# A change to a kernel

A Trainium2 kernel in Tile for eight cores. Each change is traced through the code before it is run; then its result is given, and at the end why.

## The inputs

From the reference program:

~~~python
kernel_name = 'mk_vit_tower_d1_tok_img1024_r4_a5fa00'
~~~

The reference program's inputs, by name, type and shape, before any split over the cores:

~~~text
x: bfloat16 [32, 3, 96, 96]
L0_tok_W: bfloat16 [256, 768]
L0_tok_b: bfloat16 [256]
L0_tok_pos_embd: bfloat16 [1, 36, 256]
L0_attn_wq: bfloat16 [1024, 256]
L0_attn_wk: bfloat16 [256, 256]
L0_attn_wv: bfloat16 [256, 256]
L0_attn_wo: bfloat16 [256, 1024]
L0_attn_q_norm_w: bfloat16 [64]
L0_attn_k_norm_w: bfloat16 [64]
L0_ffn_w_q: bfloat16 [256, 2048]
L0_ffn_bn_gamma: bfloat16 [2048]
L0_ffn_bn_beta: bfloat16 [2048]
L0_ffn_keys: bfloat16 [8, 64, 2, 128]
L0_ffn_down_embed: bfloat16 [4096, 256]
L0_ffn_up_embed: bfloat16 [4096, 256]
~~~

## The kernel

This version passes the check below.

~~~python
import concourse.bass as bass
import concourse.tile as tile
from concourse import mybir
F32 = mybir.dt.float32
BF = mybir.dt.bfloat16
U32 = mybir.dt.uint32
I32 = mybir.dt.int32
ALU = mybir.AluOpType
ACT = mybir.ActivationFunctionType
AX = mybir.AxisListType
def input_shard_spec():
    return {"x": (("core_a", "core_b", "hbm"), None, None, None)}
def kernel(tc, ins, outs):
    nc = tc.nc
    out = outs[0]
    ins = {k: v[tuple(slice(None) for _ in v.shape)] for k, v in ins.items()}
    out = out[:, :, :]
    with (
        tc.sbuf_pool(name="cst", bufs=1) as cst,
        tc.sbuf_pool(name="wrk", bufs=1) as wrk,
        tc.psum_pool(name="ps", bufs=5) as ps,
        tc.psum_pool(name="pt", bufs=2) as pt,
        tc.psum_pool(name="pw", bufs=1) as pw,
    ):
        def mm():
            return ps.tile([128, 512], F32, name="mm")
        def trp():
            return pt.tile([128, 8, 128], BF, name="tr")
        wz = cst.tile([128, 512], BF, name="wz")
        nc.vector.memset(wz[:], 0.0)
        wps = pw.tile([128, 512], F32, name="wps")
        def warm(n, cols=512):
            for _ in range(n):
                nc.tensor.matmul(wps[0:64, 0:cols], lhsT=wz[:, 0:64], rhs=wz[:, 0:cols], start=True, stop=True, skip_group_check=True)
        def fill(x, n, cols=512):
            with tc.issue_after(x.ins):
                warm(n, cols)
        warm(9)
        xs = cst.tile([128, 4, 6, 96], BF, name="xs")
        wt = cst.tile([128, 1792], BF, name="wt")
        nc.vector.memset(xs[32:64], 0.0)
        nc.vector.memset(wt[:, 1536:1792], 0.0)
        posb = cst.tile([72, 256], BF, name="posb")
        bb = cst.tile([72, 256], BF, name="bb")
        wqT = cst.tile([128, 2, 1024], BF, name="wqT")
        wkT = cst.tile([128, 2, 256], BF, name="wkT")
        wvT = cst.tile([128, 2, 256], BF, name="wvT")
        woT = cst.tile([128, 8, 256], BF, name="woT")
        kT = cst.tile([128, 2, 512], BF, name="kT")
        dT = cst.tile([128, 2, 4096], BF, name="dT")
        wfq = cst.tile([128, 2, 2048], BF, name="wfq")
        up = cst.tile([128, 32, 256], BF, name="up")
        gb = cst.tile([34, 128], BF, name="gb")
        ident = cst.tile([128, 128], BF, name="ident")
        nc.gpsimd.memset(ident[:], 1.0)
        nc.gpsimd.affine_select(out=ident[:], in_=ident[:], compare_op=ALU.is_equal, fill=0.0,
                                base=0, pattern=[[-1, 128]], channel_multiplier=1)
        nc.sync.dma_start(out=wt[:, 0:1536].rearrange("p (c k) -> p c k", c=2), in_=ins["L0_tok_W"].rearrange("(c p) k -> p c k", p=128))
        x = ins["x"]
        for b in range(4):
            for c in range(3):
                src = x[b, c].rearrange("(hp py) w -> py hp w", py=16)
                (nc.sync if b < 2 else nc.gpsimd).dma_start(out=xs[16 * c:16 * c + 16, b], in_=src)
        pe = ins["L0_tok_pos_embd"][0]
        nc.sync.dma_start(out=posb[0:36], in_=pe)
        nc.sync.dma_start(out=posb[36:72], in_=pe)
        nc.sync.dma_start(out=bb[:], in_=ins["L0_tok_b"].unsqueeze(0).to_broadcast([72, 256]))
        nc.sync.dma_start_transpose(out=wkT[:], in_=ins["L0_attn_wk"])
        nc.sync.dma_start_transpose(out=wqT[:], in_=ins["L0_attn_wq"])
        nc.sync.dma_start_transpose(out=wvT[:], in_=ins["L0_attn_wv"])
        nc.sync.dma_start_transpose(out=woT[:], in_=ins["L0_attn_wo"])
        nc.sync.dma_start_transpose(out=kT[:], in_=ins["L0_ffn_keys"].rearrange("h k p d -> (h k) (p d)"))
        nc.gpsimd.dma_start(out=gb[0:16], in_=ins["L0_ffn_bn_gamma"].rearrange("(c p) -> c p", p=128))
        nc.gpsimd.dma_start(out=gb[16:32], in_=ins["L0_ffn_bn_beta"].rearrange("(c p) -> c p", p=128))
        for i, nm in enumerate(("L0_attn_q_norm_w", "L0_attn_k_norm_w")):
            nc.gpsimd.dma_start(out=gb[32 + i:33 + i].rearrange("o (r d) -> o r d", r=2),
                                in_=ins[nm].unsqueeze(0).unsqueeze(1).to_broadcast([1, 2, 64]))
        bone1 = cst.tile([128, 128], BF, name="bone1")
        nc.gpsimd.memset(bone1[:], 0.0)
        nc.gpsimd.memset(bone1[0:64, 0:64], 1.0)
        nc.gpsimd.memset(bone1[64:128, 64:128], 1.0)
        epsq = cst.tile([128, 1], F32, name="epsq")
        nc.vector.memset(epsq[:], 0.01)
        epsl = cst.tile([128, 1], F32, name="epsl")
        nc.vector.memset(epsl[:], 1e-5)
        one = cst.tile([128, 1], F32, name="one")
        nc.vector.memset(one[:], 1.0)
        nc.scalar.preload_act_table_set("natural_log_exp_and_others")
        ev_i = [0]
        def evac(dst, src):
            ev_i[0] += 1
            if ev_i[0] % 2:
                nc.vector.tensor_copy(out=dst, in_=src)
            else:
                nc.scalar.copy(out=dst, in_=src)
        wT = cst.tile([128, 8, 256], BF, name="wT")
        for qt in range(2):
            t = trp()
            for j in range(4):
                for eh in range(2):
                    for ph in range(2):
                        o = 768 * eh + 8 * ph + 4 * qt + j
                        lm = nc.tensor.transpose(t[64 * ph:64 * ph + 64, 2 * j + eh, :], wt[:, o:o + 1009:16], ident[:])
            evac(wT[:, 4 * qt:4 * qt + 4, :].rearrange("p a (b c) -> p (a b) c", b=2), t[:])
        fill(lm, 6)
        xf = xs[:].rearrange("p b h w -> p (b h w)")
        for tt in range(2):
            n = 1152 - (8 if tt else 0)
            nc.vector.tensor_copy(out=xf[64:128, 1152 * tt:1152 * tt + n], in_=xf[0:64, 1152 * tt + 8:1152 * tt + 8 + n])
        pb = wrk.tile([72, 256], F32, name="pb")
        nc.gpsimd.tensor_tensor(out=pb[:], in0=posb[:], in1=bb[:], op=ALU.add)
        h1 = wrk.tile([72, 2, 256], F32, name="h1")
        for tt in range(2):
            hp_ = mm()
            for px in range(8):
                lhs = xs[:].rearrange("p b hp (wp x) -> p (b hp) wp x", x=16)[:, 12 * tt:12 * tt + 12, :, px]
                lm = nc.tensor.matmul(hp_[0:72, 0:256], lhsT=lhs, rhs=wT[:, px, :], start=(px == 0), stop=(px == 7))
            nc.vector.tensor_tensor(out=h1[:, tt], in0=hp_[0:72, 0:256], in1=pb[:], op=ALU.add)
        fill(lm, 10)
        xnp = wrk.tile([128, 2, 4, 64], BF, name="xnp")
        nc.vector.memset(xnp[:], 0.0)
        qz = wrk.tile([128, 8, 4, 64], BF, name="qz")
        nc.vector.memset(qz[:], 0.0)
        kbd = wrk.tile([128, 2, 4, 2, 36], BF, name="kbd")
        nc.vector.memset(kbd[:], 0.0)
        vbd = wrk.tile([128, 4, 2, 2, 64], BF, name="vbd")
        nc.vector.memset(vbd[:], 0.0)
        pz = wrk.tile([128, 2, 16, 64], BF, name="pz")
        nc.vector.memset(pz[:], 0.0)
        rel = cst.tile([128, 36], F32, name="rel")
        for a in range(2):
            r = rel[64 * a:64 * a + 64]
            nc.gpsimd.iota(r, pattern=[[1, 36]], base=0, channel_multiplier=-1,
                           allow_small_or_imprecise_dtypes=True)
            nc.gpsimd.affine_select(out=r, in_=r, compare_op=ALU.is_ge, fill=-1e30,
                                    base=0, pattern=[[-1, 36]], channel_multiplier=1)
            nc.gpsimd.affine_select(out=r, in_=r, compare_op=ALU.is_ge, fill=-1e30,
                                    base=16, pattern=[[1, 36]], channel_multiplier=-1)
        bias = cst.tile([128, 16, 36], BF, name="bias")
        for h in range(16):
            nc.gpsimd.tensor_scalar(out=bias[:, h, :], in0=rel[:], scalar1=float(2.0 ** (-0.5 * (h + 1))),
                                    scalar2=None, op0=ALU.mult)
        iok = cst.tile([128, 64], U32, name="iok")
        nc.gpsimd.iota(iok[:].bitcast(I32), pattern=[[1, 64]], base=0, channel_multiplier=0)
        nc.gpsimd.dma_start(out=wfq[:], in_=ins["L0_ffn_w_q"].rearrange("(c p) k -> p c k", p=128))
        nc.sync.dma_start_transpose(out=dT[:], in_=ins["L0_ffn_down_embed"])
        nc.sync.dma_start(out=up[:], in_=ins["L0_ffn_up_embed"].rearrange("(u v) d -> u v d", v=32))
        hmask = cst.tile([128, 8], BF, name="hmask")
        nc.gpsimd.memset(hmask[:], 1.0)
        nc.gpsimd.affine_select(out=hmask[:], in_=hmask[:], compare_op=ALU.is_ge, fill=0.0,
                                base=0, pattern=[[-16, 8]], channel_multiplier=1)
        nc.gpsimd.affine_select(out=hmask[:], in_=hmask[:], compare_op=ALU.is_ge, fill=0.0,
                                base=15, pattern=[[16, 8]], channel_multiplier=-1)
        selr = cst.tile([128, 16], BF, name="selr")
        nc.vector.tensor_reduce(out=selr[:], in_=ident[:].rearrange("p (h t) -> p t h", t=16), axis=AX.X, op=ALU.max)
        def layernorm(src, dst, nm, tt):
            st = wrk.tile([72, 6], F32, name=nm + "st%d" % tt)
            mv = wrk.tile([72, 2], F32, name=nm + "mv%d" % tt)
            rs = wrk.tile([72, 1], F32, name=nm + "rs%d" % tt)
            nc.vector.bn_stats(out=st[:], in_=src[:, tt, :])
            nc.vector.bn_aggr(out=mv[:], in_=st[:])
            nc.scalar.activation(out=rs[:], in_=mv[:, 1:2], func=ACT.Ln, bias=epsl[0:72])
            nc.scalar.activation(out=rs[:], in_=rs[:], func=ACT.Exp, scale=-0.5)
            nc.vector.tensor_scalar(out=dst[:, tt, :], in0=src[:, tt, :], scalar1=mv[:, 0:1],
                                    scalar2=rs[:], op0=ALU.subtract, op1=ALU.mult)
        NS = 12
        io8 = cst.tile([128, 8, 72], BF, name="io8")
        nc.gpsimd.iota(io8[:], pattern=[[1, 8], [0, 72]], base=0, channel_multiplier=0, allow_small_or_imprecise_dtypes=True)
        io16 = cst.tile([128, 16, 72], BF, name="io16")
        nc.gpsimd.iota(io16[:], pattern=[[1, 16], [0, 72]], base=0, channel_multiplier=0, allow_small_or_imprecise_dtypes=True)
        iov = cst.tile([128, 64, NS], BF, name="iov")
        for a in range(2):
            li = nc.gpsimd.iota(iov[64 * a:64 * a + 64], pattern=[[1, 64], [0, NS]], base=-32 * a, channel_multiplier=0,
                           allow_small_or_imprecise_dtypes=True)
        sta = wrk.tile([128, 8, 32], F32, name="sta")
        with tc.issue_after(li.ins):
            nc.gpsimd.memset(sta[:], 0.0)
        xn = wrk.tile([72, 2, 256], BF, name="xn")
        for tt in range(2):
            layernorm(h1, xn, "l1", tt)
            t = trp()
            for kt in range(2):
                nc.tensor.transpose(t[:, kt, 0:72], xn[:, tt, 128 * kt:128 * kt + 128], ident[0:72, 0:72])
            nc.vector.tensor_copy(out=xnp[:, :, 2 * tt:2 * tt + 2, 0:36],
                                  in_=t[:, 0:2, 0:72].rearrange("p k (h q) -> p k h q", h=2))
        gbT = cst.tile([128, 34], F32, name="gbT")
        t = trp()
        nc.tensor.transpose(t[:, 0, 0:34], gb[:], ident[0:34, 0:34])
        nc.vector.tensor_copy(out=gbT[:], in_=t[:, 0, 0:34])
        ksc = cst.tile([128, 1], F32, name="ksc")
        nc.vector.scalar_tensor_tensor(out=ksc[:], in0=gbT[:, 32:33], scalar=0.125, in1=gbT[:, 33:34],
                                       op0=ALU.mult, op1=ALU.mult)
        xr = [xnp[:, kt, :, 0:36] for kt in range(2)]
        ssel = cst.tile([128, 200], BF, name="ssel")
        nc.vector.memset(ssel[:], 0.0)
        nc.vector.memset(ssel[0:64, 0:199:22], 1.0 / 64)
        nc.vector.memset(ssel[64:128, 1:200:22], 1.0 / 64)
        bsel = cst.tile([20, 20, 64], BF, name="bsel")
        nc.scalar.copy(out=bsel[:], in_=ident[0:20, 0:20].unsqueeze(2).to_broadcast([20, 20, 64]))
        bself = bsel[:].rearrange("m c d -> m (c d)")
        qs = wrk.tile([128, 10, 144], BF, name="qs")
        sqs = wrk.tile([128, 10, 144], BF, name="sqs")
        rsn = wrk.tile([20, 2, 144], F32, name="rsn")
        rsb_ = wrk.tile([20, 2, 144], BF, name="rsb")
        lm_ = [None]
        def proj(c0, n):
            qp = mm()
            for i in range(n):
                for kt in range(2):
                    lm = nc.tensor.matmul(qp[:, 144 * i:144 * i + 144], lhsT=(wqT if c0 < 8 else wkT)[:, kt, 128 * (c0 % 8 + i):128 * (c0 % 8 + i) + 128],
                                     rhs=xr[kt], start=(kt == 0), stop=(kt == 1))
            nc.scalar.copy(out=qs[:, c0:c0 + n].rearrange("p c t -> p (c t)"), in_=qp[:, 0:144 * n])
            nc.vector.tensor_tensor(out=sqs[:, c0:c0 + n], in0=qs[:, c0:c0 + n], in1=qs[:, c0:c0 + n], op=ALU.mult)
        def norms(half, cs):
            sp = mm()
            for i, c in enumerate(cs):
                lm_[0] = nc.tensor.matmul(sp[0:20, 0:144], lhsT=ssel[:, 20 * c:20 * c + 20], rhs=sqs[:, c], start=(i == 0), stop=(i == len(cs) - 1))
            fill(lm_[0], 4, 256)
            nc.scalar.activation(out=rsn[:, half], in_=sp[0:20, 0:144], func=ACT.Ln, bias=epsq[0:20])
            nc.scalar.activation(out=rsb_[:, half], in_=rsn[:, half], func=ACT.Exp, scale=-0.5)
        def bcast(half, c0, n):
            rp = mm()
            for i in range(n):
                nc.tensor.matmul(rp[:, 144 * i:144 * i + 144], lhsT=bself[:, 128 * (c0 + i):128 * (c0 + i) + 128], rhs=rsb_[:, half],
                                 start=True, stop=True, skip_group_check=True)
            return rp
        def qscale(half, c0, n):
            rp = bcast(half, c0, n)
            nc.vector.tensor_tensor(out=qz[:, c0:c0 + n, :, 0:36].rearrange("p c i q -> p (c i) q"),
                                    in0=qs[:, c0:c0 + n, :].rearrange("p c (i q) -> p (c i) q", q=36),
                                    in1=rp[:, 0:144 * n].rearrange("p (c q) -> p c q", q=36), op=ALU.mult)
        proj(8, 2)
        proj(0, 2)
        proj(2, 2)
        norms(0, [8, 9, 0, 1, 2, 3])
        proj(4, 2)
        proj(6, 2)
        rp = bcast(0, 8, 2)
        for par in range(2):
            sl = slice(64 * par, 64 * par + 64)
            nc.vector.scalar_tensor_tensor(
                out=kbd[sl, :, :, par, :].rearrange("p c i q -> p (c i) q"),
                in0=qs[sl, 8:10].rearrange("p c (i q) -> p (c i) q", q=36), scalar=ksc[sl, 0:1],
                in1=rp[sl, 0:288].rearrange("p (c q) -> p c q", q=36), op0=ALU.mult, op1=ALU.mult)
        qscale(0, 0, 2)
        qscale(0, 2, 2)
        norms(1, [4, 5, 6, 7])
        qscale(1, 4, 2)
        qscale(1, 6, 2)
        vp = mm()
        vpv = vp[:].rearrange("p (i j d) -> p i j d", i=4, j=2)
        for i in range(4):
            for par in range(2):
                for kt in range(2):
                    wv = wvT[:, kt, :].rearrange("p (j g d) -> p g j d", j=2, g=2)[:, par]
                    nc.tensor.matmul(vpv[64 * par:64 * par + 64, i], lhsT=xnp[:, kt, i, :], rhs=wv,
                                     start=(kt == 0), stop=(kt == 1))
        for par in range(2):
            sl = slice(64 * par, 64 * par + 64)
            evac(vbd[sl, :, :, par, :], vpv[sl])
        nmx = wrk.tile([128, 4, 8], F32, name="nmx")
        oT = wrk.tile([128, 8, 144], BF, name="oT")
        scp = {}
        def scores(g):
            b, hh = g // 2, g % 2
            sp = mm()
            nc.tensor.matmul(sp[:, 0:288], lhsT=ident[:], rhs=bias[:, 8 * hh:8 * hh + 8, :].rearrange("p h k -> p (h k)"),
                             start=True, stop=False, skip_group_check=True)
            for cc in range(4):
                c = 4 * hh + cc
                for a in range(2):
                    i = 2 * b + a
                    lm_[0] = nc.tensor.matmul(sp[64 * a:64 * a + 64, 72 * cc:72 * cc + 72], lhsT=qz[:, c, i, :],
                                     rhs=kbd[:, c % 2, i].rearrange("p h k -> p (h k)"),
                                     start=False, stop=True, skip_group_check=True)
            scp[g] = sp
            fill(lm_[0], 3, 256)
        def front(g):
            b, hh = g // 2, g % 2
            sv = scp[g][:, 0:288].rearrange("p (h k) -> p h k", k=36)
            nc.vector.tensor_reduce(out=nmx[:, g], in_=sv, axis=AX.X, op=ALU.max)
            sh = wrk.tile([128, 8, 36], F32, name="sh", bufs=2)
            nc.vector.tensor_tensor(out=sh[:], in0=sv, in1=nmx[:, g].unsqueeze(2).to_broadcast([128, 8, 36]), op=ALU.subtract)
            nc.scalar.activation(out=pz[:, b, 8 * hh:8 * hh + 8, 0:36], in_=sh[:], func=ACT.Exp)
        def back(g):
            b, hh = g // 2, g % 2
            t = trp()
            for cc in range(4):
                c = 4 * hh + cc
                nc.tensor.transpose(t[:, cc, :], pz[:, b, 2 * c:2 * c + 2, :].rearrange("p h k -> p (h k)"), ident[:])
            tv = t[:, 0:4].rearrange("p c (a q) -> p c a q", a=2)[:, :, :, 0:36]
            ptt = wrk.tile([128, 4, 2, 36], BF, name="ptt", bufs=2)
            nc.vector.tensor_copy(out=ptt[:], in_=tv)
            op = mm()
            o_ = op[:, 0:288].rearrange("p (cc j a q) -> p j cc a q", cc=2, j=2, a=2)
            dn_ = mm()
            nc.tensor.matmul(dn_[:, 0:288], lhsT=bone1[:], rhs=ptt[:].rearrange("p c a q -> p (c a q)"), start=True, stop=True)
            for j in range(2):
                for a in range(2):
                    lm_[0] = nc.tensor.matmul(o_[:, j, :, a, :], lhsT=vbd[:, 2 * b + a, j].rearrange("p h d -> p (h d)"),
                                     rhs=ptt[:].rearrange("p (cc j) a q -> p j cc a q", j=2)[:, j, :, a, :],
                                     start=True, stop=True, skip_group_check=True)
            fill(lm_[0], 3, 256)
            rc = wrk.tile([128, 288], F32, name="rc", bufs=2)
            nc.scalar.activation(out=rc[:], in_=dn_[:, 0:288], func=ACT.Ln)
            nc.scalar.activation(out=rc[:], in_=rc[:], func=ACT.Exp, scale=-1.0)
            nc.vector.tensor_tensor(out=oT[:, 4 * hh:4 * hh + 4, 72 * b:72 * b + 72],
                                    in0=op[:, 0:288].rearrange("p (c t) -> p c t", c=4),
                                    in1=rc[:].rearrange("p (c t) -> p c t", c=4), op=ALU.mult)
        scores(0)
        front(0)
        scores(1)
        front(1)
        scores(2)
        back(0)
        front(2)
        scores(3)
        back(1)
        front(3)
        back(2)
        back(3)
        h2 = wrk.tile([72, 2, 256], F32, name="h2")
        x2 = wrk.tile([72, 2, 256], BF, name="x2")
        qr = wrk.tile([128, 2, 8, 128], BF, name="qr")
        x2T = wrk.tile([128, 2, 144], BF, name="x2T")
        for tt in range(2):
            ap_ = mm()
            for c in range(8):
                lm = nc.tensor.matmul(ap_[0:72, 0:256], lhsT=oT[:, c, 72 * tt:72 * tt + 72], rhs=woT[:, c, :],
                                 start=(c == 0), stop=(c == 7))
            fill(lm, 8 if tt else 2)
            nc.vector.tensor_tensor(out=h2[:, tt], in0=ap_[0:72, 0:256], in1=h1[:, tt], op=ALU.add)
            layernorm(h2, x2, "l2", tt)
            t = trp()
            for kt in range(2):
                nc.tensor.transpose(t[:, kt, 0:72], x2[:, tt, 128 * kt:128 * kt + 128], ident[0:72, 0:72])
            nc.vector.tensor_copy(out=x2T[:, :, 72 * tt:72 * tt + 72].rearrange("p k (r h) -> p k h r", h=2),
                                  in_=t[:, 0:2, 0:72].rearrange("p k (h r) -> p k h r", h=2))
        h2b = wrk.tile([72, 2, 2, 256], BF, name="h2b")
        with tc.issue_after(li.ins):
            nc.gpsimd.tensor_copy(out=h2b[:, :, 0], in_=h2[:])
            nc.gpsimd.tensor_tensor(out=h2b[:, :, 1], in0=h2[:], in1=h2b[:, :, 0], op=ALU.subtract)
        qb = wrk.tile([128, 16, 144], BF, name="qb")
        bs = wrk.tile([128, 16, 6], F32, name="bs")
        with tc.issue_after(li.ins):
            nc.gpsimd.memset(qr[:], 0.0)
        for c0 in range(0, 16, 3):
            n = min(3, 16 - c0)
            qp = mm()
            for i in range(n):
                for kt in range(2):
                    lm = nc.tensor.matmul(qp[:, 144 * i:144 * i + 144], lhsT=wfq[:, kt, 128 * (c0 + i):128 * (c0 + i) + 128],
                                     rhs=x2T[:, kt, :], start=(kt == 0), stop=(kt == 1))
            for i in range(n):
                nc.vector.bn_stats(out=bs[:, c0 + i, :], in_=qp[:, 144 * i:144 * i + 144])
            nc.scalar.copy(out=qb[:, c0:c0 + n, :].rearrange("p c t -> p (c t)"), in_=qp[:, 0:144 * n])
        fill(lm, 20, 256)
        st = wrk.tile([128, 2, 16], F32, name="st")
        ms = wrk.tile([128, 16, 2], F32, name="ms")
        m2 = wrk.tile([128, 16, 2], F32, name="m2")
        bsv = bs[:].rearrange("p c (e k) -> p c e k", e=2)
        nc.vector.tensor_scalar(out=ms[:], in0=bsv[:, :, :, 1], scalar1=0.25, scalar2=None, op0=ALU.mult)
        nc.vector.tensor_tensor(out=m2[:], in0=ms[:], in1=ms[:], op=ALU.mult)
        nc.vector.scalar_tensor_tensor(out=m2[:], in0=bsv[:, :, :, 2], scalar=1.0 / 1152, in1=m2[:], op0=ALU.mult, op1=ALU.add)
        nc.vector.tensor_reduce(out=st[:, 0, :], in_=ms[:], axis=AX.X, op=ALU.add)
        nc.vector.tensor_reduce(out=st[:, 1, :], in_=m2[:], axis=AX.X, op=ALU.add)
        with tc.collective(replica_groups=[list(range(8))], shared_outs=[sta[:]], sems=1) as cc:
            (recv,) = cc.sems
            inc = cc.remote_dma_broadcast_einops(sta[:], st[:].rearrange("p a b -> p (a b)"), remote_sem=recv, repeat="R p f -> S p R f")
            cc.wait_inc(recv, inc, acquire=[sta[:]])
        S = wrk.tile([128, 32], F32, name="S")
        nc.vector.tensor_reduce(out=S[:], in_=sta[:].rearrange("p r c -> p c r"), axis=AX.X, op=ALU.add)
        var = wrk.tile([128, 16], F32, name="var")
        nc.vector.scalar_tensor_tensor(out=var[:], in0=S[:, 0:16], scalar=1.0 / 16, in1=S[:, 0:16], op0=ALU.mult, op1=ALU.mult)
        nc.vector.tensor_tensor(out=var[:], in0=S[:, 16:32], in1=var[:], op=ALU.subtract)
        nc.scalar.activation(out=var[:], in_=var[:], func=ACT.Ln, bias=epsl[:])
        nc.scalar.activation(out=var[:], in_=var[:], func=ACT.Exp, scale=-0.5)
        bna = wrk.tile([128, 16], F32, name="bna")
        bnc = wrk.tile([128, 16], F32, name="bnc")
        nc.vector.tensor_tensor(out=bna[:], in0=var[:], in1=gbT[:, 0:16], op=ALU.mult)
        nc.vector.scalar_tensor_tensor(out=bnc[:], in0=S[:, 0:16], scalar=-0.25, in1=bna[:], op0=ALU.mult, op1=ALU.mult)
        nc.vector.tensor_tensor(out=bnc[:], in0=gbT[:, 16:32], in1=bnc[:], op=ALU.add)
        qn = wrk.tile([128, 16, 144], BF, name="qn")
        for c in range(16):
            if c % 8 in (2, 6):
                nc.gpsimd.tensor_scalar(out=qn[:, c, :], in0=qb[:, c, :], scalar1=bna[:, c:c + 1], scalar2=bnc[:, c:c + 1],
                                        op0=ALU.mult, op1=ALU.add)
            elif c % 8 in (1, 4):
                ql = nc.scalar.activation(out=qn[:, c, :], in_=qb[:, c, :], func=ACT.Identity, scale=bna[:, c:c + 1], bias=bnc[:, c:c + 1])
            else:
                nc.vector.tensor_scalar(out=qn[:, c, :], in0=qb[:, c, :], scalar1=bna[:, c:c + 1], scalar2=bnc[:, c:c + 1],
                                        op0=ALU.mult, op1=ALU.add)
        for p in range(2):
            diag = qr[:, p].rearrange("q h t -> q (h t)")
            dap = bass.AP(diag.tensor, diag.offset, [diag.ap[0], [144, 8], [1, 16]])
            nc.vector.tensor_copy(out=dap, in_=qn[:, 8 * p:8 * p + 8, 128:144])
        sk = wrk.tile([128, 18, 64], U32, name="sk")
        mx = wrk.tile([128, 18, 8], F32, name="mx")
        M6 = 0xFFFFFFC0
        for p in range(2):
            sp = mm()
            for h in range(8):
                nc.tensor.matmul(sp[:, 64 * h:64 * h + 64], lhsT=qn[:, 8 * p + h, 0:128], rhs=kT[:, p, 64 * h:64 * h + 64], start=True, stop=True,
                                 skip_group_check=True)
            nc.vector.scalar_tensor_tensor(out=sk[:, 9 * p:9 * p + 8, :], in0=sp[:].bitcast(U32).rearrange("p (h k) -> p h k", k=64),
                                           scalar=M6, in1=iok[:].unsqueeze(1).to_broadcast([128, 8, 64]),
                                           op0=ALU.bitwise_and, op1=ALU.bitwise_or)
            for g in range(8):
                nc.vector.max(out=mx[:, 9 * p + g, :], in_=sk[:, 9 * p + g, :].bitcast(F32))
        sp = mm()
        for p in range(2):
            for h in range(8):
                nc.tensor.matmul(sp[:, 64 * p:64 * p + 64], lhsT=qr[:, p, h, :], rhs=kT[:, p, 64 * h:64 * h + 64], start=(h == 0), stop=(h == 7),
                                 skip_group_check=True)
        nc.vector.scalar_tensor_tensor(out=sk[:, 8:18:9, :], in0=sp[:, 0:128].bitcast(U32).rearrange("p (a k) -> p a k", k=64),
                                       scalar=M6, in1=iok[:].unsqueeze(1).to_broadcast([128, 2, 64]),
                                       op0=ALU.bitwise_and, op1=ALU.bitwise_or)
        for p in range(2):
            nc.vector.max(out=mx[:, 9 * p + 8, :], in_=sk[:, 9 * p + 8, :].bitcast(F32))
        H = wrk.tile([128, 144, 32], BF, name="H")
        for v0 in range(0, 32, 3):
            n = min(3, 32 - v0)
            hp_ = mm() if v0 % 9 == 6 else trp()[:].rearrange("p a b -> p (a b)").bitcast(F32)
            for i in range(n):
                for kt in range(2):
                    lm = nc.tensor.matmul(hp_[:, 144 * i:144 * i + 144], lhsT=dT[:, kt, :].rearrange("p (u v) -> p v u", v=32)[:, v0 + i, :], rhs=x2T[:, kt, :],
                                     start=(kt == 0), stop=(kt == 1))
            if v0 == 30:
                fill(lm, 5, 256)
            with tc.issue_after(ql.ins):
                gl = nc.scalar.activation(out=H[:].rearrange("p t v -> p v t")[:, v0:v0 + n, :],
                                          in_=hp_[:, 0:144 * n].rearrange("p (v t) -> p v t", t=144), func=ACT.Gelu_apprx_tanh)
        with tc.issue_after(gl.ins):
            nc.scalar.preload_act_table_set("natural_log_exp_and_others")
        idx = wrk.tile([128, 18, 8], U32, name="idx")
        nc.vector.tensor_scalar(out=idx[:, 0:9], in0=mx[:, 0:9].bitcast(U32), scalar1=63, scalar2=6,
                                op0=ALU.bitwise_and, op1=ALU.logical_shift_left)
        nc.vector.tensor_scalar(out=idx[:, 9:18], in0=mx[:, 9:18].bitcast(U32), scalar1=63, scalar2=None, op0=ALU.bitwise_and)
        dl = wrk.tile([128, 18, 8], F32, name="dl")
        nc.vector.scalar_tensor_tensor(out=dl[:], in0=mx[:], scalar=0.5, in1=mx[:, :, 0:1].to_broadcast([128, 18, 8]),
                                       op0=ALU.subtract, op1=ALU.subtract)
        V = wrk.tile([128, 9, 20], F32, name="V")
        E = wrk.tile([128, 9, 20], U32, name="E")
        def pairs(eng, o, a, op):
            ax, ay = a[:, 0:9], a[:, 9:18]
            eng.tensor_tensor(out=o[:, :, 0:8], in0=ax[:, :, 0:1].to_broadcast([128, 9, 8]), in1=ay, op=op)
            eng.tensor_tensor(out=o[:, :, 8:12], in0=ax[:, :, 1:2].to_broadcast([128, 9, 4]), in1=ay[:, :, 0:4], op=op)
            eng.tensor_tensor(out=o[:, :, 12:16].rearrange("p g (a b) -> p g a b", b=2),
                              in0=ax[:, :, 2:4].unsqueeze(3).to_broadcast([128, 9, 2, 2]),
                              in1=ay[:, :, 0:2].unsqueeze(2).to_broadcast([128, 9, 2, 2]), op=op)
            eng.tensor_tensor(out=o[:, :, 16:20], in0=ax[:, :, 4:8], in1=ay[:, :, 0:1].to_broadcast([128, 9, 4]), op=op)
        pairs(nc.vector, V, dl, ALU.add)
        pairs(nc.gpsimd, E, idx, ALU.add)
        nc.vector.scalar_tensor_tensor(out=E[:], in0=V[:].bitcast(U32), scalar=0xFFFFF000, in1=E[:],
                                       op0=ALU.bitwise_and, op1=ALU.bitwise_or)
        top = wrk.tile([128, 9, 8], F32, name="top")
        for g in range(9):
            nc.vector.max(out=top[:, g, :], in_=E[:, g, :].bitcast(F32))
        ui = wrk.tile([128, 3, 72], U32, name="ui")
        topf = top[:].rearrange("p g k -> p (g k)")
        nc.vector.tensor_scalar(out=ui[:, 0], in0=topf.bitcast(U32), scalar1=20, scalar2=29,
                                op0=ALU.logical_shift_left, op1=ALU.logical_shift_right)
        nc.vector.tensor_scalar(out=ui[:, 1], in0=topf.bitcast(U32), scalar1=23, scalar2=28,
                                op0=ALU.logical_shift_left, op1=ALU.logical_shift_right)
        nc.vector.tensor_scalar(out=ui[:, 2], in0=topf.bitcast(U32), scalar1=31, scalar2=None, op0=ALU.bitwise_and)
        arr = wrk.tile([128, 4, 72], BF, name="arr")
        nc.gpsimd.tensor_copy(out=arr[:, 0:3], in_=ui[:])
        ex = wrk.tile([128, 9, 8], F32, name="ex")
        es = wrk.tile([128, 9], F32, name="es")
        rex = wrk.tile([128, 4, 8, 8], BF, name="rex")
        sc = wrk.tile([128, 4, 72], BF, name="sc")
        idv = ident[:].rearrange("p (s h) -> p h s", h=2)
        srv = selr[:].rearrange("p (s h) -> p h s", h=2)
        def spread(j0, j1, f):
            n = j1 - j0
            nc.vector.tensor_tensor(out=rex[:, j0:j1], in0=arr[:, j0:j1, 64:72].unsqueeze(2).to_broadcast([128, n, 8, 8]),
                                    in1=hmask[:].unsqueeze(1).unsqueeze(3).to_broadcast([128, n, 8, 8]), op=ALU.mult)
            tp = mm()
            tpv = tp[:, 0:72 * n].rearrange("p (j s) -> p j s", j=n)
            for j in range(n):
                for hf in range(2):
                    o_ = tpv[64 * hf:64 * hf + 64, j]
                    nc.tensor.matmul(o_[:, 0:64], lhsT=arr[:, j0 + j, 0:64], rhs=idv[:, hf], start=True, stop=True, skip_group_check=True)
                    lm = nc.tensor.matmul(o_[:, 64:72], lhsT=rex[:, j0 + j].rearrange("p a b -> p (a b)"), rhs=srv[:, hf],
                                          start=True, stop=True, skip_group_check=True)
            fill(lm, f, 256)
            nc.vector.tensor_copy(out=sc[:, j0:j1], in_=tpv)
        nc.scalar.activation(out=ex[:], in_=top[:], func=ACT.Exp, bias=one[:])
        spread(0, 3, 4)
        nc.vector.tensor_reduce(out=es[:], in_=ex[:], axis=AX.X, op=ALU.add)
        nc.vector.reciprocal(out=es[:], in_=es[:])
        nc.vector.tensor_tensor(out=arr[:, 3].rearrange("p (g k) -> p g k", k=8), in0=ex[:],
                                in1=es[:].unsqueeze(2).to_broadcast([128, 9, 8]), op=ALU.mult)
        spread(3, 4, 12)
        O1 = wrk.tile([128, 8, 72], BF, name="O1")
        O2 = wrk.tile([128, 16, 72], BF, name="O2")
        nc.vector.tensor_tensor(out=O1[:], in0=io8[:], in1=sc[:, 0].unsqueeze(1).to_broadcast([128, 8, 72]), op=ALU.is_equal)
        nc.vector.tensor_tensor(out=O2[:], in0=io16[:], in1=sc[:, 1].unsqueeze(1).to_broadcast([128, 16, 72]), op=ALU.is_equal)
        nc.vector.tensor_tensor(out=O1[:], in0=O1[:], in1=sc[:, 3].unsqueeze(1).to_broadcast([128, 8, 72]), op=ALU.mult)
        WH = wrk.tile([128, 2, 2, 36, 32], BF, name="WH")
        ob = wrk.tile([72, 2, 256], BF, name="ob")
        Hv = H[:].rearrange("p (s h) v -> p s h v", h=2)
        every = wrk.tile([72, 2, 8, 256], BF, name="every")
        of = out.rearrange("b n e -> (b n) e").rearrange("(r t p) e -> t p r e", r=8, t=2)
        obT = wrk.tile([128, 2, 2, 72], BF, name="obT")
        def final(tt, dh):
            op = mm()
            dsl = slice(128 * dh, 128 * dh + 128)
            for i in range(2):
                nc.tensor.matmul(op[:, 0:72], lhsT=h2b[:, tt, i, dsl], rhs=ident[0:72, 0:72], start=(i == 0), stop=False)
            for v in range(32):
                nc.tensor.matmul(op[:, 0:72], lhsT=up[:, v, dsl], rhs=WH[:, tt, :, :, v].rearrange("p h s -> p (h s)"),
                                 start=False, stop=(v == 31))
            nc.vector.tensor_copy(out=obT[:, tt, dh], in_=op[:, 0:72])
            t = trp()
            nc.tensor.transpose(t[0:72, 0, :], obT[:, tt, dh], ident[:])
            nc.vector.tensor_copy(out=ob[:, tt, dsl], in_=t[0:72, 0, :])
        def gather(tt):
            with tc.collective(replica_groups=[list(range(8))], shared_outs=[every[:, tt]], sems=1) as cc:
                (recv,) = cc.sems
                inc = cc.remote_dma_broadcast_einops(every[:, tt], ob[:, tt], remote_sem=recv, repeat="R p f -> S p R f")
                cc.wait_inc(recv, inc, acquire=[every[:, tt]])
            nc.sync.dma_start(out=of[tt], in_=every[:, tt])
        for g in range(6):
            tt = g // 3
            s0 = NS * g
            Bc = wrk.tile([128, 64, NS], BF, name="Bc", bufs=2)
            nc.vector.tensor_tensor(out=Bc[:], in0=iov[:], in1=sc[:, 2, s0:s0 + NS].unsqueeze(1).to_broadcast([128, 64, NS]),
                                    op=ALU.is_equal)
            A = wrk.tile([128, 8, 16, NS], BF, name="A", bufs=3)
            eng = nc.gpsimd if g in (1, 4) else nc.vector
            eng.tensor_tensor(out=A[:], in0=O1[:, :, s0:s0 + NS].unsqueeze(2).to_broadcast([128, 8, 16, NS]),
                              in1=O2[:, :, s0:s0 + NS].unsqueeze(1).to_broadcast([128, 8, 16, NS]), op=ALU.mult)
            Av = A[:].rearrange("p a b s -> p (a b) s")
            for k in range(2):
                wp = mm()
                for j in range(6):
                    lm = nc.tensor.matmul(wp[:, 64 * j:64 * j + 64], lhsT=Av[:, :, 6 * k + j], rhs=Bc[:, :, 6 * k + j],
                                     start=True, stop=True, skip_group_check=True)
                wpv = wp[:, 0:384].rearrange("p (s h v) -> p s h v", h=2, v=32)
                r0 = s0 + 6 * k - 36 * tt
                who = WH[:, tt, :, r0:r0 + 6, :].rearrange("p h s v -> p s h v")
                we = wrk.tile([128, 6, 2, 32], BF, name="we", bufs=3)
                nc.scalar.copy(out=we[:], in_=wpv)
                nc.vector.tensor_tensor(out=who, in0=we[:], in1=Hv[:, s0 + 6 * k:s0 + 6 * k + 6], op=ALU.mult)
            if g in (0, 1, 2):
                fill(lm, 6, 256)
            if g in (3, 4):
                final(0, g - 3)
            if g == 4:
                gather(0)
        final(1, 0)
        final(1, 1)
        gather(1)
~~~

## The check

Each version is built for the chip and then run in the instruction-level simulator with its race detector on. The run must end, and the outputs must be finite and agree with the reference within bounds. A version can fail by a data race, a semaphore race, a deadlock, NaN or inf, wrong values, a read of memory that it has not written, or a refusal by the build. The simulator fills memory that was never written with NaN and refuses most reads of bytes that still belong to an earlier tile. Tile gives a tile its slot at its first write; tiles of one tag take their slots in the order in which the code first writes them, while other ready work may be reordered; a deadlock over slots is found when the kernel is built.

## Change 1, to the kernel above

~~~diff
--- before.py
+++ after.py
@@ -101,7 +101,8 @@
                     for ph in range(2):
                         o = 768 * eh + 8 * ph + 4 * qt + j
                         lm = nc.tensor.transpose(t[64 * ph:64 * ph + 64, 2 * j + eh, :], wt[:, o:o + 1009:16], ident[:])
-            evac(wT[:, 4 * qt:4 * qt + 4, :].rearrange("p a (b c) -> p (a b) c", b=2), t[:])
+            for k in range(2):
+                evac(wT[:, 4 * qt + 2 * k:4 * qt + 2 * k + 2, :].rearrange("p a (b c) -> p (a b) c", b=2), t[:, 4 * k:4 * k + 4])
         fill(lm, 6)
         xf = xs[:].rearrange("p b h w -> p (b h w)")
         for tt in range(2):
@@ -274,7 +275,7 @@
                                      rhs=kbd[:, c % 2, i].rearrange("p h k -> p (h k)"),
                                      start=False, stop=True, skip_group_check=True)
             scp[g] = sp
-            fill(lm_[0], 3, 256)
+            fill(lm_[0], 3, 128)
         def front(g):
             b, hh = g // 2, g % 2
             sv = scp[g][:, 0:288].rearrange("p (h k) -> p h k", k=36)
@@ -300,13 +301,46 @@
                     lm_[0] = nc.tensor.matmul(o_[:, j, :, a, :], lhsT=vbd[:, 2 * b + a, j].rearrange("p h d -> p (h d)"),
                                      rhs=ptt[:].rearrange("p (cc j) a q -> p j cc a q", j=2)[:, j, :, a, :],
                                      start=True, stop=True, skip_group_check=True)
-            fill(lm_[0], 3, 256)
+            fill(lm_[0], 3, 128)
             rc = wrk.tile([128, 288], F32, name="rc", bufs=2)
             nc.scalar.activation(out=rc[:], in_=dn_[:, 0:288], func=ACT.Ln)
             nc.scalar.activation(out=rc[:], in_=rc[:], func=ACT.Exp, scale=-1.0)
             nc.vector.tensor_tensor(out=oT[:, 4 * hh:4 * hh + 4, 72 * b:72 * b + 72],
                                     in0=op[:, 0:288].rearrange("p (c t) -> p c t", c=4),
                                     in1=rc[:].rearrange("p (c t) -> p c t", c=4), op=ALU.mult)
+        h2 = wrk.tile([72, 2, 256], F32, name="h2")
+        x2 = wrk.tile([72, 2, 256], BF, name="x2")
+        x2T = wrk.tile([128, 2, 144], BF, name="x2T")
+        qb = wrk.tile([128, 16, 144], BF, name="qb")
+        bs = wrk.tile([128, 16, 2, 6], F32, name="bs")
+        qr = wrk.tile([128, 2, 8, 128], BF, name="qr")
+        with tc.issue_after(li.ins):
+            nc.gpsimd.memset(qr[:], 0.0)
+        def attn_out(tt):
+            ap_ = mm()
+            for c in range(8):
+                lm = nc.tensor.matmul(ap_[0:72, 0:256], lhsT=oT[:, c, 72 * tt:72 * tt + 72], rhs=woT[:, c, :],
+                                      start=(c == 0), stop=(c == 7))
+            fill(lm, 9 if tt else 2, 256)
+            nc.vector.tensor_tensor(out=h2[:, tt], in0=ap_[0:72, 0:256], in1=h1[:, tt], op=ALU.add)
+            layernorm(h2, x2, "l2", tt)
+            t = trp()
+            for kt in range(2):
+                nc.tensor.transpose(t[:, kt, 0:72], x2[:, tt, 128 * kt:128 * kt + 128], ident[0:72, 0:72])
+            nc.vector.tensor_copy(out=x2T[:, :, 72 * tt:72 * tt + 72].rearrange("p k (r h) -> p k h r", h=2),
+                                  in_=t[:, 0:2, 0:72].rearrange("p k (h r) -> p k h r", h=2))
+        def ffn_q(tt):
+            for c0, n in ((0, 6), (6, 5), (11, 5)):
+                qp = mm()
+                for i in range(n):
+                    for kt in range(2):
+                        lm = nc.tensor.matmul(qp[:, 72 * i:72 * i + 72], lhsT=wfq[:, kt, 128 * (c0 + i):128 * (c0 + i) + 128],
+                                              rhs=x2T[:, kt, 72 * tt:72 * tt + 72], start=(kt == 0), stop=(kt == 1))
+                for i in range(n):
+                    nc.vector.bn_stats(out=bs[:, c0 + i, tt, :], in_=qp[:, 72 * i:72 * i + 72])
+                nc.scalar.copy(out=qb[:, c0:c0 + n, 72 * tt:72 * tt + 72], in_=qp[:, 0:72 * n].rearrange("p (c t) -> p c t", t=72))
+            if tt:
+                fill(lm, 24, 256)
         scores(0)
         front(0)
         scores(1)
@@ -316,51 +350,23 @@
         front(2)
         scores(3)
         back(1)
+        attn_out(0)
         front(3)
         back(2)
+        ffn_q(0)
         back(3)
-        h2 = wrk.tile([72, 2, 256], F32, name="h2")
-        x2 = wrk.tile([72, 2, 256], BF, name="x2")
-        qr = wrk.tile([128, 2, 8, 128], BF, name="qr")
-        x2T = wrk.tile([128, 2, 144], BF, name="x2T")
-        for tt in range(2):
-            ap_ = mm()
-            for c in range(8):
-                lm = nc.tensor.matmul(ap_[0:72, 0:256], lhsT=oT[:, c, 72 * tt:72 * tt + 72], rhs=woT[:, c, :],
-                                 start=(c == 0), stop=(c == 7))
-            fill(lm, 8 if tt else 2)
-            nc.vector.tensor_tensor(out=h2[:, tt], in0=ap_[0:72, 0:256], in1=h1[:, tt], op=ALU.add)
-            layernorm(h2, x2, "l2", tt)
-            t = trp()
-            for kt in range(2):
-                nc.tensor.transpose(t[:, kt, 0:72], x2[:, tt, 128 * kt:128 * kt + 128], ident[0:72, 0:72])
-            nc.vector.tensor_copy(out=x2T[:, :, 72 * tt:72 * tt + 72].rearrange("p k (r h) -> p k h r", h=2),
-                                  in_=t[:, 0:2, 0:72].rearrange("p k (h r) -> p k h r", h=2))
+        attn_out(1)
+        ffn_q(1)
         h2b = wrk.tile([72, 2, 2, 256], BF, name="h2b")
         with tc.issue_after(li.ins):
             nc.gpsimd.tensor_copy(out=h2b[:, :, 0], in_=h2[:])
             nc.gpsimd.tensor_tensor(out=h2b[:, :, 1], in0=h2[:], in1=h2b[:, :, 0], op=ALU.subtract)
-        qb = wrk.tile([128, 16, 144], BF, name="qb")
-        bs = wrk.tile([128, 16, 6], F32, name="bs")
-        with tc.issue_after(li.ins):
-            nc.gpsimd.memset(qr[:], 0.0)
-        for c0 in range(0, 16, 3):
-            n = min(3, 16 - c0)
-            qp = mm()
-            for i in range(n):
-                for kt in range(2):
-                    lm = nc.tensor.matmul(qp[:, 144 * i:144 * i + 144], lhsT=wfq[:, kt, 128 * (c0 + i):128 * (c0 + i) + 128],
-                                     rhs=x2T[:, kt, :], start=(kt == 0), stop=(kt == 1))
-            for i in range(n):
-                nc.vector.bn_stats(out=bs[:, c0 + i, :], in_=qp[:, 144 * i:144 * i + 144])
-            nc.scalar.copy(out=qb[:, c0:c0 + n, :].rearrange("p c t -> p (c t)"), in_=qp[:, 0:144 * n])
-        fill(lm, 20, 256)
         st = wrk.tile([128, 2, 16], F32, name="st")
-        ms = wrk.tile([128, 16, 2], F32, name="ms")
-        m2 = wrk.tile([128, 16, 2], F32, name="m2")
-        bsv = bs[:].rearrange("p c (e k) -> p c e k", e=2)
-        nc.vector.tensor_scalar(out=ms[:], in0=bsv[:, :, :, 1], scalar1=0.25, scalar2=None, op0=ALU.mult)
-        nc.vector.tensor_tensor(out=m2[:], in0=ms[:], in1=ms[:], op=ALU.mult)
+        ms = wrk.tile([128, 16, 4], F32, name="ms")
+        m2 = wrk.tile([128, 16, 4], F32, name="m2")
+        bsv = bs[:].rearrange("p c t (e k) -> p c (t e) k", e=2)
+        nc.vector.tensor_scalar(out=ms[:], in0=bsv[:, :, :, 1], scalar1=0.125, scalar2=None, op0=ALU.mult)
+        nc.vector.scalar_tensor_tensor(out=m2[:], in0=ms[:], scalar=2.0, in1=ms[:], op0=ALU.mult, op1=ALU.mult)
         nc.vector.scalar_tensor_tensor(out=m2[:], in0=bsv[:, :, :, 2], scalar=1.0 / 1152, in1=m2[:], op0=ALU.mult, op1=ALU.add)
         nc.vector.tensor_reduce(out=st[:, 0, :], in_=ms[:], axis=AX.X, op=ALU.add)
         nc.vector.tensor_reduce(out=st[:, 1, :], in_=m2[:], axis=AX.X, op=ALU.add)
@@ -382,10 +388,10 @@
         nc.vector.tensor_tensor(out=bnc[:], in0=gbT[:, 16:32], in1=bnc[:], op=ALU.add)
         qn = wrk.tile([128, 16, 144], BF, name="qn")
         for c in range(16):
-            if c % 8 in (2, 6):
+            if c % 8 in (2, 6) or c == 12:
                 nc.gpsimd.tensor_scalar(out=qn[:, c, :], in0=qb[:, c, :], scalar1=bna[:, c:c + 1], scalar2=bnc[:, c:c + 1],
                                         op0=ALU.mult, op1=ALU.add)
-            elif c % 8 in (1, 4):
+            elif c % 8 in (1, 5) or c == 11:
                 ql = nc.scalar.activation(out=qn[:, c, :], in_=qb[:, c, :], func=ACT.Identity, scale=bna[:, c:c + 1], bias=bnc[:, c:c + 1])
             else:
                 nc.vector.tensor_scalar(out=qn[:, c, :], in0=qb[:, c, :], scalar1=bna[:, c:c + 1], scalar2=bnc[:, c:c + 1],
@@ -418,7 +424,7 @@
         for p in range(2):
             nc.vector.max(out=mx[:, 9 * p + 8, :], in_=sk[:, 9 * p + 8, :].bitcast(F32))
         H = wrk.tile([128, 144, 32], BF, name="H")
-        for v0 in range(0, 32, 3):
+        def hgroup(v0, after):
             n = min(3, 32 - v0)
             hp_ = mm() if v0 % 9 == 6 else trp()[:].rearrange("p a b -> p (a b)").bitcast(F32)
             for i in range(n):
@@ -427,9 +433,12 @@
                                      start=(kt == 0), stop=(kt == 1))
             if v0 == 30:
                 fill(lm, 5, 256)
-            with tc.issue_after(ql.ins):
+            with tc.issue_after(after.ins):
                 gl = nc.scalar.activation(out=H[:].rearrange("p t v -> p v t")[:, v0:v0 + n, :],
                                           in_=hp_[:, 0:144 * n].rearrange("p (v t) -> p v t", t=144), func=ACT.Gelu_apprx_tanh)
+            return gl
+        for v0 in range(0, 27, 3):
+            gl = hgroup(v0, ql)
         with tc.issue_after(gl.ins):
             nc.scalar.preload_act_table_set("natural_log_exp_and_others")
         idx = wrk.tile([128, 18, 8], U32, name="idx")
@@ -441,16 +450,16 @@
                                        op0=ALU.subtract, op1=ALU.subtract)
         V = wrk.tile([128, 9, 20], F32, name="V")
         E = wrk.tile([128, 9, 20], U32, name="E")
-        def pairs(eng, o, a, op):
+        def pairs(eng, eng0, o, a, op):
             ax, ay = a[:, 0:9], a[:, 9:18]
-            eng.tensor_tensor(out=o[:, :, 0:8], in0=ax[:, :, 0:1].to_broadcast([128, 9, 8]), in1=ay, op=op)
+            eng0.tensor_tensor(out=o[:, :, 0:8], in0=ax[:, :, 0:1].to_broadcast([128, 9, 8]), in1=ay, op=op)
             eng.tensor_tensor(out=o[:, :, 8:12], in0=ax[:, :, 1:2].to_broadcast([128, 9, 4]), in1=ay[:, :, 0:4], op=op)
             eng.tensor_tensor(out=o[:, :, 12:16].rearrange("p g (a b) -> p g a b", b=2),
                               in0=ax[:, :, 2:4].unsqueeze(3).to_broadcast([128, 9, 2, 2]),
                               in1=ay[:, :, 0:2].unsqueeze(2).to_broadcast([128, 9, 2, 2]), op=op)
             eng.tensor_tensor(out=o[:, :, 16:20], in0=ax[:, :, 4:8], in1=ay[:, :, 0:1].to_broadcast([128, 9, 4]), op=op)
-        pairs(nc.vector, V, dl, ALU.add)
-        pairs(nc.gpsimd, E, idx, ALU.add)
+        pairs(nc.vector, nc.vector, V, dl, ALU.add)
+        pairs(nc.gpsimd, nc.vector, E, idx, ALU.add)
         nc.vector.scalar_tensor_tensor(out=E[:], in0=V[:].bitcast(U32), scalar=0xFFFFF000, in1=E[:],
                                        op0=ALU.bitwise_and, op1=ALU.bitwise_or)
         top = wrk.tile([128, 9, 8], F32, name="top")
@@ -485,7 +494,9 @@
                                           start=True, stop=True, skip_group_check=True)
             fill(lm, f, 256)
             nc.vector.tensor_copy(out=sc[:, j0:j1], in_=tpv)
-        nc.scalar.activation(out=ex[:], in_=top[:], func=ACT.Exp, bias=one[:])
+        el = nc.scalar.activation(out=ex[:], in_=top[:], func=ACT.Exp, bias=one[:])
+        hgroup(27, el)
+        hgroup(30, el)
         spread(0, 3, 4)
         nc.vector.tensor_reduce(out=es[:], in_=ex[:], axis=AX.X, op=ALU.add)
         nc.vector.reciprocal(out=es[:], in_=es[:])
@@ -503,18 +514,24 @@
         every = wrk.tile([72, 2, 8, 256], BF, name="every")
         of = out.rearrange("b n e -> (b n) e").rearrange("(r t p) e -> t p r e", r=8, t=2)
         obT = wrk.tile([128, 2, 2, 72], BF, name="obT")
-        def final(tt, dh):
-            op = mm()
-            dsl = slice(128 * dh, 128 * dh + 128)
-            for i in range(2):
-                nc.tensor.matmul(op[:, 0:72], lhsT=h2b[:, tt, i, dsl], rhs=ident[0:72, 0:72], start=(i == 0), stop=False)
-            for v in range(32):
-                nc.tensor.matmul(op[:, 0:72], lhsT=up[:, v, dsl], rhs=WH[:, tt, :, :, v].rearrange("p h s -> p (h s)"),
-                                 start=False, stop=(v == 31))
-            nc.vector.tensor_copy(out=obT[:, tt, dh], in_=op[:, 0:72])
-            t = trp()
-            nc.tensor.transpose(t[0:72, 0, :], obT[:, tt, dh], ident[:])
-            nc.vector.tensor_copy(out=ob[:, tt, dsl], in_=t[0:72, 0, :])
+        def final(tt, r0, r1):
+            n = r1 - r0
+            for dh in range(2):
+                op = mm()
+                o_ = op[:, 0:2 * n]
+                dsl = slice(128 * dh, 128 * dh + 128)
+                rid = ident[0:72, 0:72].rearrange("p (h r) -> p h r", h=2)[:, :, r0:r1]
+                for i in range(2):
+                    nc.tensor.matmul(o_, lhsT=h2b[:, tt, i, dsl], rhs=rid, start=(i == 0), stop=False)
+                for v in range(32):
+                    lm = nc.tensor.matmul(o_, lhsT=up[:, v, dsl], rhs=WH[:, tt, :, r0:r1, v], start=False, stop=(v == 31))
+                nc.vector.tensor_copy(out=obT[:, tt, dh].rearrange("p (h r) -> p h r", h=2)[:, :, r0:r1],
+                                      in_=o_.rearrange("p (h r) -> p h r", h=2))
+        def turn(tt):
+            for dh in range(2):
+                t = trp()
+                nc.tensor.transpose(t[0:72, 0, :], obT[:, tt, dh], ident[:])
+                nc.vector.tensor_copy(out=ob[:, tt, 128 * dh:128 * dh + 128], in_=t[0:72, 0, :])
         def gather(tt):
             with tc.collective(replica_groups=[list(range(8))], shared_outs=[every[:, tt]], sems=1) as cc:
                 (recv,) = cc.sems
@@ -528,7 +545,7 @@
             nc.vector.tensor_tensor(out=Bc[:], in0=iov[:], in1=sc[:, 2, s0:s0 + NS].unsqueeze(1).to_broadcast([128, 64, NS]),
                                     op=ALU.is_equal)
             A = wrk.tile([128, 8, 16, NS], BF, name="A", bufs=3)
-            eng = nc.gpsimd if g in (1, 4) else nc.vector
+            eng = nc.gpsimd if g % 2 else nc.vector
             eng.tensor_tensor(out=A[:], in0=O1[:, :, s0:s0 + NS].unsqueeze(2).to_broadcast([128, 8, 16, NS]),
                               in1=O2[:, :, s0:s0 + NS].unsqueeze(1).to_broadcast([128, 8, 16, NS]), op=ALU.mult)
             Av = A[:].rearrange("p a b s -> p (a b) s")
@@ -545,10 +562,12 @@
                 nc.vector.tensor_tensor(out=who, in0=we[:], in1=Hv[:, s0 + 6 * k:s0 + 6 * k + 6], op=ALU.mult)
             if g in (0, 1, 2):
                 fill(lm, 6, 256)
-            if g in (3, 4):
-                final(0, g - 3)
+            if g == 2:
+                final(0, 0, 36)
+                turn(0)
+                gather(0)
             if g == 4:
-                gather(0)
-        final(1, 0)
-        final(1, 1)
+                final(1, 0, 24)
+        final(1, 24, 36)
+        turn(1)
         gather(1)
~~~

### Trace

1. Hunks in order.
 - `evac` split in two per `qt` (tag "tr", `wT`).
 - Fill widths 256 to 128 (`wps` only).
 - New `attn_out(tt)` and `ffn_q(tt)`; `bs` grows to [128,16,2,6]; `qr` memset moves earlier.
 - Call order: `attn_out(0)` after `back(1)`, `ffn_q(0)` after `back(2)`, the tt=1 halves after `back(3)`. `ms`/`m2` become [128,16,4].
 - `qn` engine split changes.
 - `hgroup`: the last two H groups move after the top-k `Exp`.
 - `pairs` gets `eng0`; the first E block goes to VectorE.
 - `final` works on a range of r; `turn` is split off; `A` uses GpSimd for odd g; `gather(0)` moves to g==2.

2. `evac` split. For qt=0, k=1 the source is `t[:, 4:8]`, [128,4,128]; the target is `wT[:, 2:4, :]` seen as [128,(2 2),128]. The index 2j+eh matches (a b) with j=2,3. Both halves together cover a=0..3, as before. Could VectorE and ScalarE read this one bank at once? The Trainium skill's PSUM page makes any two engines on one bank and quadrant a collision, reads included. Both reads are of the same tile `t`, and Tile serialises two engines on a bank within a tensor, so they take turns. Four calls instead of two leave the parity of `ev_i` unchanged for `vbd`.

3. `attn_out(0)` early. It reads `oT[:, c, 0:72]` for c=0..7. `back(0)` writes c 0..3 and `back(1)` c 4..7, both at `72 * b` with b=0. So all 576 columns exist before the read. `attn_out(1)` needs `back(2)` and `back(3)`, both earlier in the code. `h1`, `woT` and `epsl` were written long before. `layernorm` uses names ending in tt, so its bufs=1 tags are each used once.

4. Slots of "mm" (5) around the move. First writes: sp2, dn/op of back(0), sp3, dn/op of back(1), `ap_`, dn/op of back(2), three `qp`. Does anything need a slot whose release lies behind itself? sp3 lives until `front(3)`, which needs only VectorE and ScalarE work. While it lives there are back(1)'s two tiles and `ap_`: four at most. back(1)'s tiles are freed by its own `rc` and `oT` steps. "tr" is used by back(1), attn_out(0), back(2): each is freed by a copy right after its transposes. No cycle forms.

5. `ffn_q`. Groups (0,6), (6,5), (11,5) cover c=0..15. Columns: 6*72=432 fp32, 1728 bytes, inside one bank. Each `start=(kt == 0)` clears the bank's bits, but group i−1 has already had kt=1, so nothing open is lost. The rhs `x2T[:, kt, 72*tt:+72]` is written by the copy in `attn_out(tt)` for that tt. `qb[:, c0:c0+n, 72*tt:+72]` is [128,n,72], equal to the rearranged input. Both tt fill all 144 columns before `qn` reads `qb`.

6. Statistics. One `bn_stats` over 72 values gives two (count, mean, M2) triples of 36. `bsv` merges (t e) with strides 6 and 3: regular, giving four triples per c. ms = mean/8; the sum over four is (average mean)/2, as before (mean/4, two of them). m2 = 2·mean²/64 + 36·var/1152 = (mean²+var)/32; four of these give E[x²]/8, where formerly two of /16 also gave /8. After eight cores S0=4·mean and S1=E[x²], which is what `1.0 / 16` and `-0.25` expect. The constants agree.

7. `qr` memset earlier. It is the first write, and the diagonal copy from `qn` comes later in code; Tile orders that overlap. `h2b` still reads `h2` after both `attn_out` calls. `bs`, `ms` and `m2` add 640 bytes per partition, a small growth.

8. `qn` engines. GpSimd: 2,6,10,12,14. ScalarE: 1,5,9,11,13. VectorE: the other six. Every c is covered once, and `ql` is bound (last c=13). All operands are in SBUF, so GpSimd is legal.

9. `hgroup`. range(0,27,3) covers v 0..26; 27 covers 27..29; 30 covers 30,31. Is the tag sound? 27%9=0 and 30%9=3, so both take "tr". Their slots come from groups 18 and 21, whose gelus follow only `ql`. They are held until after `el`, and `el` needs `top`, which comes from `mx` through "mm" tiles; no "tr" tile is written in between. `spread` uses "mm". So there is no circular wait. Table set: the `Exp` at `el` is followed by `Gelu_apprx_tanh`, and a load before each activation needing one is placed by the compiler's pass, as the ScalarE page states. The original kernel also reaches gelu without an explicit preload. Later ScalarE work is only copies, present in every set.

10. `pairs` for E. VectorE adds uint32 through fp32, exact below 2^24; idx sums are at most 63·64+63=4095. Columns 0:8 go to VectorE and 8:20 to GpSimd, disjoint, and the bitwise op on `E[:]` waits for both. Operands all start at partition 0.

11. `final`. Token p of `h2` is h·36+r; `rid` picks columns (h, r0:r1), `WH[:, tt, :, r0:r1, v]` has the same order, and `obT` is viewed (h r). The output is 2n columns flat against a [.,2,n] rhs; the passing code already pairs flat `qp` columns with the [128,4,36] `xr`. The sizes are equal: 72, 48, 24. The bank holds one group of 2 + 32 matmuls, opened once.

12. Is `WH` written before each `final`? For g=2, k=1: s0=24, r0=30, so g=0..2 fill r 0..35 of tt=0; `final(0, 0, 36)` follows. g=3,4 fill r 0..23 of tt=1: s0=48 gives r0=12 and 18. `final(1, 0, 24)` reads precisely that, and g=5 fills 24..35 before `final(1, 24, 36)`. `turn(1)` reads `obT` only after both pieces. `H` is complete, step 9.

13. `gather(0)` after g=2. `ob[:, 0]` is filled by both dh of `turn(0)`. Sends and waits are Tile's collective with its own `recv`; its unseen ready signals are unchanged in form. Could the wait stall GpSimd's A for g=3 or 5? Even so, apart from the peers' ready signals, each core's send waits for its own tt=0 work, which uses g=0..2, so every send can leave. A has three slots; A(3) reuses A(0)'s after its matmuls, which precede in PE order.

14. Weighing: no fault found. The riskiest new access is the partial read of `WH` at g==4, closed by `r0 = s0 + 6 * k - 36 * tt` reaching 18..23 there; next is the held "tr" pair behind `el`, closed by `spread` taking `mm()`. The forecast is a pass, with residual doubt in the builder's handling of the repeated table switch and the moved collective.

Verdict before the run: it passes the check (chance of passing: 86 in 100).

### Result

The version was refused by the build.

~~~text
AssertionError: integer add on dt.uint32: in0 coalesces to more than two free dims as uint16 limbs (BoxedI64Pairs([[288, 128], [16, 9], [0, 8], [1, 2]])); slice it so at most one free dim is strided
~~~

## Trying a fix

The message refuses a uint32 add whose in0 has three free dims as uint16 limbs: [16, 9], [0, 8], [1, 2]. A row of 288 limbs is 18·8 uint32 words, so the tensor is `idx`; [16, 9] steps its nine groups, and [0, 8] is `ax[:, :, 0:1].to_broadcast([128, 9, 8])`. The group step and the repeat cannot merge, and the limb pair adds a third dim. The line `pairs(nc.gpsimd, nc.vector, E, idx, ALU.add)` put this add on VectorE; step 10 judged only its size. A repair must combine the words on VectorE without an integer add. The x half is masked by 63 and shifted left by 6, the y half is masked by 63, so their bits are disjoint and `ALU.bitwise_or` gives the same sum. GpSimd's adds were accepted before and stay.

~~~diff
--- before.py
+++ after.py
@@ -451,7 +451,7 @@
         V = wrk.tile([128, 9, 20], F32, name="V")
         E = wrk.tile([128, 9, 20], U32, name="E")
-        def pairs(eng, eng0, o, a, op):
+        def pairs(eng, eng0, o, a, op, op0):
             ax, ay = a[:, 0:9], a[:, 9:18]
-            eng0.tensor_tensor(out=o[:, :, 0:8], in0=ax[:, :, 0:1].to_broadcast([128, 9, 8]), in1=ay, op=op)
+            eng0.tensor_tensor(out=o[:, :, 0:8], in0=ax[:, :, 0:1].to_broadcast([128, 9, 8]), in1=ay, op=op0)
             eng.tensor_tensor(out=o[:, :, 8:12], in0=ax[:, :, 1:2].to_broadcast([128, 9, 4]), in1=ay[:, :, 0:4], op=op)
             eng.tensor_tensor(out=o[:, :, 12:16].rearrange("p g (a b) -> p g a b", b=2),
@@ -459,6 +459,6 @@
                               in1=ay[:, :, 0:2].unsqueeze(2).to_broadcast([128, 9, 2, 2]), op=op)
             eng.tensor_tensor(out=o[:, :, 16:20], in0=ax[:, :, 4:8], in1=ay[:, :, 0:1].to_broadcast([128, 9, 4]), op=op)
-        pairs(nc.vector, nc.vector, V, dl, ALU.add)
-        pairs(nc.gpsimd, nc.vector, E, idx, ALU.add)
+        pairs(nc.vector, nc.vector, V, dl, ALU.add, ALU.add)
+        pairs(nc.gpsimd, nc.vector, E, idx, ALU.add, ALU.bitwise_or)
         nc.vector.scalar_tensor_tensor(out=E[:], in0=V[:].bitcast(U32), scalar=0xFFFFF000, in1=E[:],
                                        op0=ALU.bitwise_and, op1=ALU.bitwise_or)
~~~

The only integer add left in `pairs` is on GpSimd, as in the passing version, and the `V` adds are fp32. The OR works on raw bits, so no limbs are needed, and the values of `E` are unchanged. No tile or slot is added. What remains is a second fault behind this early refusal, in `final`, the held Gelu groups or the moved `gather(0)`; the trace of these shows none, so a pass is likely. Chance of passing: 86 in 100.

The patched version passed the check.

The run confirms that the build takes the patched version and that it passes the check; it was not run on a chip. The patch cures the fault: the integer add is gone from VectorE, and the result is the same. It gives up nothing, since the block stays there. "The only integer add left in `pairs`" is wrong in number: three adds on `E` remain, all on GpSimd. Nor did a repair have to do without the integer add: slicing the broadcast add, as the message asks, is another mend, at the price of more instructions.

## Why change 1 failed

The deciding rule comes from the message alone: a uint32 add that is lowered to uint16 limbs may not have an input that coalesces to more than two free dims. The Trainium skill's GPSIMD page says that this engine adds 32-bit integers natively when both inputs and the output share one such dtype. Before the change all four adds on `E` stood on `nc.gpsimd`, so none of them met the limit.

On a chip. The build refuses this version, so no program exists and nothing reaches a chip.

The trace in hindsight. Step 10 went wrong. It examined `pairs(nc.gpsimd, nc.vector, E, idx, ALU.add)` but checked only value range, overlap of columns and start partition. It assumed that VectorE takes a uint32 add as an ordinary fp32 one, "exact below 2^24". That is what the VectorE page states for integer operands; the message shows that the builder handles this add as uint16 limbs, which does not contradict the page but adds a limit on the operand's shape that a range check cannot see.

The float `V` call with the same shapes was already on VectorE. The difference in dtype marked the one operation with no precedent in the kernel: every other uint32 operation on `nc.vector` is bitwise or a shift. The masks and the shift that make the add unnecessary were printed in the two `idx` lines. Step 14 placed its doubt in the table switch and the collective instead, and the run of the patched version found no fault in either.

The count "four at most" in step 4 leaves out the two tiles of `back(0)`, which nothing orders to be read out before sp3 is first written, so all five slots can be in use. Its conclusion stands, because each slot waits only for accesses to earlier tiles, and here none of these accesses needs a tile of "mm" or "tr" that is first written later in the code.

To carry over. When a uint32 add moves from GpSimd to VectorE, treat it as a new operation for the builder: write each input out as uint16 limbs and check that at most two free dims remain once those that can merge have merged, broadcast dims included, as well as checking the value range.
